# A change to a kernel

A Trainium2 kernel in raw Bass. Each change is traced through the code before it is run; then its result is given, and at the end why.

## The inputs

From the reference program:

~~~python
kernel_name = 'mk_macaron_d1_jaxref_r8_90a7e0'
_drawn_inputs = setup_inputs
def setup_inputs(seed: int=0):
    np.random.seed(seed)
    _w = jnp.asarray
    def _L0_attn_setup():
        import jax, jax.numpy as jnp
        import numpy as np
        N_HEAD = 16
        EPS = 1e-05
        ROPE_BASE = 10000.0
        key = jax.random.key(seed)
        ks = jax.random.split(key, 6)
        B, T, C = (2, 256, 128)
        s = 0.02
        return {'x': jax.random.normal(ks[0], (B, T, C), dtype=jnp.float32), 'wq': jax.random.normal(ks[1], (C, C), dtype=jnp.float32) * s, 'wk': jax.random.normal(ks[2], (C, C), dtype=jnp.float32) * s, 'wv': jax.random.normal(ks[3], (C, C), dtype=jnp.float32) * s, 'wproj': jax.random.normal(ks[4], (C, C), dtype=jnp.float32) * s, 'g_rms': jnp.ones((C // N_HEAD,), dtype=jnp.float32)}
    _L0_attn_in = _L0_attn_setup()
    def _L0_ffn_setup():
        import jax, jax.numpy as jnp
        import numpy as np
        D_MODEL, D_FF, N_EXP = (128, 512, 8)
        key = jax.random.key(seed)
        ks = jax.random.split(key, 8)
        s = lambda fan_in: 1.0 / np.sqrt(fan_in)
        x = jax.random.normal(ks[0], (4, 256, D_MODEL), dtype=jnp.float32)
        Wr = jax.random.uniform(ks[1], (N_EXP, D_MODEL), jnp.float32, -s(D_MODEL), s(D_MODEL))
        br = jax.random.uniform(ks[2], (N_EXP,), jnp.float32, -s(D_MODEL), s(D_MODEL))
        W1 = jax.random.uniform(ks[3], (N_EXP, D_FF, D_MODEL), jnp.float32, -s(D_MODEL), s(D_MODEL))
        b1 = jax.random.uniform(ks[4], (N_EXP, D_FF), jnp.float32, -s(D_MODEL), s(D_MODEL))
        W2 = jax.random.uniform(ks[5], (N_EXP, D_MODEL, D_FF), jnp.float32, -s(D_FF), s(D_FF))
        b2 = jax.random.uniform(ks[6], (N_EXP, D_MODEL), jnp.float32, -s(D_FF), s(D_FF))
        return {'x': x, 'Wr': Wr, 'br': br, 'W1': W1, 'b1': b1, 'W2': W2, 'b2': b2}
    _L0_ffn_in = _L0_ffn_setup()
    _d = {'L0_attn_x': _L0_attn_in['x'], 'L0_attn_wq': _L0_attn_in['wq'], 'L0_attn_wk': _L0_attn_in['wk'], 'L0_attn_wv': _L0_attn_in['wv'], 'L0_attn_wproj': _L0_attn_in['wproj'], 'L0_attn_g_rms': _L0_attn_in['g_rms'], 'L0_ffn_Wr': _L0_ffn_in['Wr'], 'L0_ffn_br': _L0_ffn_in['br'], 'L0_ffn_W1': _L0_ffn_in['W1'], 'L0_ffn_b1': _L0_ffn_in['b1'], 'L0_ffn_W2': _L0_ffn_in['W2'], 'L0_ffn_b2': _L0_ffn_in['b2']}
    _x0 = _d['L0_attn_x']
    _d['L0_attn_x'] = jax.random.normal(jax.random.fold_in(jax.random.key(seed), 1), (16, 256, 128), dtype=_x0.dtype)
    del _x0
    return _d
def setup_inputs(seed=0):
    import zlib
    import numpy as np
    out = dict(_drawn_inputs(seed))
    spreads = {'L0_attn_g_rms': (1.0, 0.6)}
    factors = {'L0_attn_wq': 6.196, 'L0_attn_wk': 8.0, 'L0_attn_wv': 5.443, 'L0_attn_wproj': 5.307}
    for name, (base, spread) in spreads.items():
        noise = np.random.default_rng([zlib.crc32(name.encode()), seed]).standard_normal(out[name].shape)
        drawn = base * np.exp(spread * noise) if base else spread * noise
        out[name] = jnp.asarray(drawn.astype(out[name].dtype))
    for name, factor in factors.items():
        out[name] = (out[name] * factor).astype(out[name].dtype)
    return out
~~~

## The kernel

This version passes the check below.

~~~python
import concourse.bass as bass
from concourse import mybir
from contextlib import ExitStack
import numpy as np
P = 128
SEQ_TILES = 2
N_SEQ = 16
N_TILES = N_SEQ * SEQ_TILES
T = SEQ_TILES * P
N_HEAD = 16
HD = P // N_HEAD
N_EXP = 8
D_FF = 512
FC = D_FF // P
EPS = 1e-5
S_TILES = N_TILES + N_EXP - 1
CH = 4
N_CHUNK = N_TILES // CH
GH = 4
N_GRP = N_HEAD // GH
SPLIT = 3 * HD
def program(nc, x, wqkvT, wpT, g_rms, wrT, br, w1T, b1, w2T, b2,
            ident, before, ones, expert_rank, tile_start, rope_cos, rope_sin, out):
    F32, F32R, I32 = mybir.dt.float32, mybir.dt.float32r, mybir.dt.int32
    ALU, ACT, AX = mybir.AluOpType, mybir.ActivationFunctionType, mybir.AxisListType.X
    ds = bass.ds
    sorted_x = nc.dram_tensor("sorted_x", [S_TILES * P, P], F32).ap()
    sorted_y = nc.dram_tensor("sorted_y", [S_TILES * P, P], F32).ap()
    x_tiles = x.rearrange("(j p) d -> p j d", p=P)
    out_tiles = out.rearrange("(j p) d -> p j d", p=P)
    sorted_x_tiles = sorted_x.rearrange("(t p) d -> p t d", p=P)
    sorted_y_tiles = sorted_y.rearrange("(t p) d -> p t d", p=P)
    ctx = ExitStack()
    with ctx:
        def sb(name, shape, dt=F32):
            return ctx.enter_context(nc.sbuf_tensor(name, shape, dt))
        def pb(name, shape=(P, 512), dt=F32):
            return ctx.enter_context(nc.psum_tensor(name, list(shape), dt))
        def sem(name):
            return ctx.enter_context(nc.semaphore(name))
        X = sb("X", [P, N_TILES, P])
        XN = sb("XN", [P, N_TILES, P])
        W1 = sb("W1", [P, N_EXP * D_FF])
        W2 = sb("W2", [P, N_EXP * D_FF])
        B1 = sb("B1", [P, N_EXP * D_FF])
        B2 = sb("B2", [P, N_EXP * P])
        Wqkv = sb("Wqkv", [P, 3 * P])
        Wp = sb("Wp", [P, P])
        Wr = sb("Wr", [P, N_EXP])
        Br = sb("Br", [P, N_EXP])
        I = sb("I", [P, P])
        Before = sb("Before", [P, P])
        Ones = sb("Ones", [P, P])
        Rank = sb("Rank", [P, N_EXP])
        Start = sb("Start", [1, S_TILES])
        G8 = sb("G8", [P, HD])
        Cos = sb("Cos", [P, SEQ_TILES, HD])
        Sin = sb("Sin", [P, SEQ_TILES, HD])
        RopeA = sb("RopeA", [P, SEQ_TILES, 2, HD])
        RopeB = sb("RopeB", [P, SEQ_TILES, 2, HD])
        St = sb("St", [P, N_TILES, 6])
        Mean = sb("Mean", [P, N_TILES])
        Dm = sb("Dm", [P, N_TILES])
        Var = sb("Var", [P, N_TILES])
        Std = sb("Std", [P, N_TILES])
        Rstd = sb("Rstd", [P, N_TILES])
        XnT = sb("XnT", [P, 2, CH * P])
        Lg = sb("Lg", [P, N_TILES, N_EXP])
        Hot = sb("Hot", [P, N_TILES, N_EXP])
        Seen = sb("Seen", [P, N_TILES, N_EXP])
        Mx = sb("Mx", [P, N_TILES])
        OneCol = sb("OneCol", [P, N_TILES])
        Base = sb("Base", [P, N_EXP])
        Pad = sb("Pad", [P, N_EXP])
        PadI = sb("PadI", [P, N_EXP], I32)
        End = sb("End", [P, N_EXP])
        SlotF = sb("SlotF", [P, N_TILES])
        SlotI = sb("SlotI", [P, N_TILES], I32)
        ExpC = sb("ExpC", [1, S_TILES, N_EXP])
        ExpF = sb("ExpF", [1, S_TILES])
        ExpI = sb("ExpI", [1, S_TILES], I32)
        Xs = sb("Xs", [P, 3, P])
        XsT = sb("XsT", [P, 3, P])
        Hs = sb("Hs", [P, 3, D_FF])
        HsT = sb("HsT", [P, 3, D_FF])
        Ys = sb("Ys", [P, 3, P])
        Qk = sb("Qk", [P, N_TILES, 2, P])
        V = sb("V", [P, N_TILES, P])
        Vg = sb("Vg", [P, N_GRP, SEQ_TILES, GH, 32])
        Sq = sb("Sq", [P, 2, SEQ_TILES, 2 * P])
        Ss = sb("Ss", [P, 2, SEQ_TILES * 2 * N_HEAD])
        Rr = sb("Rr", [P, 2, SEQ_TILES * 2 * N_HEAD])
        Nrm = sb("Nrm", [P, 2, SEQ_TILES, 2, P])
        Rot = sb("Rot", [P, 2, SEQ_TILES, 2, P])
        HiLo = sb("HiLo", [P, 2, SEQ_TILES, 2, GH, 4, HD], F32R)
        Zero = sb("Zero", [P, HD])
        Group = sb("Group", [P, 2, SEQ_TILES, 2, GH, HD])
        QkT = sb("QkT", [P, N_GRP, 2, T], F32R)
        Smax = sb("Smax", [P, N_GRP, GH, SEQ_TILES])
        Nmax = sb("Nmax", [P, N_GRP, SEQ_TILES, GH])
        NmaxT = sb("NmaxT", [GH, N_GRP, T], F32R)
        Pt = XN[:].rearrange("p (a h c x) d -> p a h c (x d)", a=2, h=GH, c=2)
        YuT = sb("YuT", [P, 2, T])
        Rden = sb("Rden", [P, SEQ_TILES, GH])
        Yn = sb("Yn", [P, SEQ_TILES, P])
        YnT = sb("YnT", [P, T])
        PS = pb("PS", [P, 8, 512])
        x_in = sem("x_in")
        route_in = sem("route_in")
        w_in = sem("w_in")
        pad_in = sem("pad_in")
        step_done = sem("step_done")
        stats_done = sem("stats_done")
        ss_sum = sem("ss_sum")
        rms_ready = sem("rms_ready")
        rotA_ready = sem("rotA_ready")
        tables_ready = sem("tables_ready")
        vg_ready = sem("vg_ready")
        ln_var = sem("ln_var")
        ln_std = sem("ln_std")
        xn_ready = sem("xn_ready")
        xnT_ps = sem("xnT_ps")
        xnT_ready = sem("xnT_ready")
        logits_ps = sem("logits_ps")
        totals_ready = sem("totals_ready")
        counts_ps = sem("counts_ps")
        slots_ready = sem("slots_ready")
        scattered = sem("scattered")
        xs_in = [sem(f"xs_in{u}") for u in range(3)]
        xsT_ps = sem("xsT_ps")
        xsT_ready = sem("xsT_ready")
        h_ps = sem("h_ps")
        h_ready = sem("h_ready")
        hT_ps = sem("hT_ps")
        hT_ready = sem("hT_ready")
        y_ps = sem("y_ps")
        y_ready = sem("y_ready")
        y_out = [sem(f"y_out{u}") for u in range(3)]
        gathered = [sem(f"gathered{c}") for c in range(N_CHUNK)]
        x_done = sem("x_done")
        stored = sem("stored")
        qkv_ps = sem("qkv_ps")
        sq_ready = sem("sq_ready")
        v_ready = sem("v_ready")
        ss_ready = sem("ss_ready")
        rms_std = sem("rms_std")
        nrm_ready = sem("nrm_ready")
        rotB_ready = sem("rotB_ready")
        qk_ready = sem("qk_ready")
        group_ready = sem("group_ready")
        hi_ready = sem("hi_ready")
        hilo_ready = sem("hilo_ready")
        qkT_ps = sem("qkT_ps")
        qkT_ready = sem("qkT_ready")
        max_in = [sem(f"max_in{g}") for g in range(N_GRP)]
        smax_ps = sem("smax_ps")
        smax_ready = sem("smax_ready")
        nmax_ready = sem("nmax_ready")
        nmaxT_ps = sem("nmaxT_ps")
        nmaxT_ready = sem("nmaxT_ready")
        score_ps = sem("score_ps")
        exp_ready = sem("exp_ready")
        yu_ps = sem("yu_ps")
        yu_ready = sem("yu_ready")
        yb_ps = sem("yb_ps")
        rden_ready = sem("rden_ready")
        yn_ready = sem("yn_ready")
        ynT_ps = sem("ynT_ps")
        ynT_ready = sem("ynT_ready")
        proj_ps = sem("proj_ps")
        x_attn = sem("x_attn")
        const_done = sem("const_done")
        block = ctx.enter_context(nc.Block())
        N_ALL = N_SEQ * N_GRP
        def after(n, first):
            return not (isinstance(n, int) and n < first)
        def attention(eng, step):
            def static(n):
                return lambda d: [(n + d, (n + d) % N_GRP, (n + d) // N_GRP)] if 0 <= n + d < N_ALL else []
            for n in range(-3, N_ALL + 4):
                step(static(n))
        N_STEP = S_TILES // 3
        @block.sync
        def _(sp):
            for c in range(4):
                a, b = c * N_TILES // 4, (c + 1) * N_TILES // 4
                sp.dma_start(X[:, a:b, :], x_tiles[:, a:b, :]).then_inc(x_in, 16)
            for dst, src in ((I, ident), (Wr, wrT), (Br, br.partition_broadcast(P)),
                             (Before, before), (Ones, ones), (Rank, expert_rank),
                             (Start, tile_start)):
                sp.dma_start(dst[:], src).then_inc(route_in, 16)
            for dst, src in ((W1, w1T), (W2, w2T), (B1, b1.partition_broadcast(P)),
                             (B2, b2.partition_broadcast(P)), (Wqkv, wqkvT), (Wp, wpT),
                             (G8, g_rms.partition_broadcast(P)), (Cos, rope_cos), (Sin, rope_sin)):
                sp.dma_start(dst[:], src).then_inc(w_in, 16)
            def experts(k):
                if k == 0:
                    sp.wait_ge(pad_in, 32)
                sp.wait_ge(scattered, 16 * N_TILES * (k + 1))
                def load(t, u, wait=True):
                    if wait:
                        sp.wait_ge(xsT_ps, k * S_TILES + t - 2)
                    sp.dma_start(Xs[:, u, :], sorted_x_tiles[:, ds(t, 1), :].squeeze(1)).then_inc(xs_in[u], 16)
                def store(t, u):
                    sp.wait_ge(y_ready, k * S_TILES + t + 1)
                    sp.dma_start(sorted_y_tiles[:, ds(t, 1), :].squeeze(1), Ys[:, u, :]).then_inc(y_out[u], 16)
                for u in range(3):
                    load(u, u, wait=False)
                with sp.Fori(1, N_STEP) as i:
                    for u in range(3):
                        load(3 * i + u, u)
                        store(3 * i + (u - 3), u)
                for u in range(3):
                    store(S_TILES - 3 + u, u)
            experts(0)
            def step(at):
                for m, g, b in at(2):
                    sp.wait_ge(nmaxT_ready, m + 1)
                    sp.dma_start(QkT[SPLIT:P:32, g, 0, :].bitcast(F32), NmaxT[:, g, :].bitcast(F32)).then_inc(max_in[g], 16)
            attention(sp, step)
            experts(1)
            for c in range(N_CHUNK):
                sp.wait_ge(x_done, N_CHUNK + c + 1)
                sp.dma_start(out_tiles[:, CH * c:CH * c + CH, :], X[:, CH * c:CH * c + CH, :]).then_inc(stored, 16)
            sp.wait_ge(stored, 16 * N_CHUNK)
        @block.gpsimd
        def _(pool):
            pool.dma_start(sorted_x[0:N_TILES * P, :], x).then_inc(pad_in, 16)
            pool.dma_start(sorted_x[N_TILES * P:S_TILES * P, :], x[0:(S_TILES - N_TILES) * P, :]).then_inc(pad_in, 16)
            nc.gpsimd.memset(HiLo[:, :, :, :, :, 3, :].bitcast(F32), 0.0).then_inc(const_done, 1)
            nc.gpsimd.memset(Vg[:], 0.0).then_inc(const_done, 1)
            pool.wait_ge(const_done, 2)
            nc.gpsimd.memset(Vg[:, :, :, :, HD:HD + 1], 1.0).then_inc(const_done, 1)
            nc.gpsimd.memset(HiLo[:, :, :, 1, :, 3, 0:1].bitcast(F32), 1.0).then_inc(const_done, 1)
            nc.gpsimd.memset(Zero[:], 0.0).then_inc(const_done, 1)
            pool.wait_ge(const_done, 5)
            def scatter(k):
                pool.wait_ge(slots_ready, k + 1)
                if k == 0:
                    pool.wait_ge(pad_in, 32)
                pool.wait_ge(xn_ready, [N_CHUNK, 3 * N_CHUNK][k])
                for j in range(N_TILES):
                    pool.indirect_dma_start(
                        sorted_x, bass.IndirectOffsetOnAxis(ap=SlotI[:, j:j + 1], axis=0),
                        XN[:, j, :], None).then_inc(scattered, 16)
            def gather(k):
                for u in range(3):
                    pool.wait_ge(y_out[u], 16 * N_STEP * (k + 1))
                for j in range(N_TILES):
                    pool.indirect_dma_start(
                        XN[:, j, :], None, sorted_y,
                        bass.IndirectOffsetOnAxis(ap=SlotI[:, j:j + 1], axis=0)).then_inc(gathered[j // CH], 16)
            scatter(0)
            pool.wait_ge(scattered, 16 * N_TILES)
            gather(0)
            pool.wait_ge(tables_ready, 1)
            with pool.Fori(0, N_SEQ // 2) as i:
                for par in range(2):
                    b = 2 * i + par
                    pool.wait_ge(nrm_ready, b + 1)
                    rot = Rot[:, par].rearrange("p t q (h s d) -> p (t q) h s d", s=2, d=HD // 2)
                    nrm = Nrm[:, par].rearrange("p t q (h s d) -> p (t q) h s d", s=2, d=HD // 2)
                    tab = RopeB[:].rearrange("p t q (s d) -> p (t q) s d", s=2)
                    for s in range(2):
                        last = nc.gpsimd.tensor_tensor(
                            rot[:, :, :, s, :], nrm[:, :, :, 1 - s, :],
                            tab[:, :, s, :].unsqueeze(2).to_broadcast([P, 2 * SEQ_TILES, N_HEAD, HD // 2]), ALU.mult)
                    last.then_inc(rotB_ready, 1)
            pool.wait_ge(qk_ready, N_SEQ)
            pool.wait_ge(v_ready, N_SEQ)
            def split(m, g, b):
                hl, src = HiLo[:, g % 2], Group[:, g % 2]
                wide = [P, SEQ_TILES, GH, HD]
                nc.gpsimd.tensor_copy(src, Qk[:, ds(SEQ_TILES * b, SEQ_TILES), :, GH * HD * g:GH * HD * (g + 1)]
                                      .rearrange("p t q (h d) -> p t q h d", d=HD)).then_inc(group_ready, 1)
                pool.wait_ge(group_ready, m + 1)
                if after(m, 2):
                    pool.wait_ge(qkT_ps, 2 * m - 2)
                for qk, hi in ((0, 0), (0, 2), (1, 0), (1, 1)):
                    last = nc.gpsimd.tensor_tensor(hl[:, :, qk, :, hi, :], src[:, :, qk],
                                                   Zero[:].unsqueeze(1).unsqueeze(1).to_broadcast(wide), ALU.add)
                last.then_inc(hi_ready, 1)
                if after(m, 1):
                    pool.wait_ge(hilo_ready, m)
                if after(m, 7):
                    pool.wait_ge(yu_ps, m - 6)
                pool.wait_ge(hi_ready, m + 1)
                for qk, lo in ((0, 1), (1, 2)):
                    last = nc.gpsimd.tensor_tensor(hl[:, :, qk, :, lo, :], src[:, :, qk],
                                                   hl[:, :, qk, :, 0, :].bitcast(F32), ALU.subtract)
                last.then_inc(hilo_ready, 1)
            def v_group(n, g, b):
                if isinstance(n, int) and n >= 4:
                    pool.wait_ge(yu_ps, n - 3)
                nc.gpsimd.tensor_copy(Vg[:, g, :, :, 0:HD],
                                      V[:, ds(SEQ_TILES * b, SEQ_TILES), GH * HD * g:GH * HD * (g + 1)]
                                      .rearrange("p t (h d) -> p t h d", d=HD)).then_inc(vg_ready, 1)
            def step(at):
                for m in at(3):
                    split(*m)
                for n in at(0):
                    v_group(*n)
            attention(pool, step)
            scatter(1)
            pool.wait_ge(scattered, 32 * N_TILES)
            gather(1)
        @block.tensor
        def _(pe):
            pe.wait_ge(route_in, 16 * 7)
            def transpose_chunk(c, base):
                n = base + c
                pe.wait_ge(xn_ready, n + 1)
                if n >= 2:
                    pe.wait_ge(xnT_ready, n - 1)
                for u in range(CH):
                    last = nc.tensor.transpose(PS[:, c % 2, u * P:(u + 1) * P], XN[:, CH * c + u, :], I[:])
                last.then_inc(xnT_ps, 1)
            def route(k):
                base = 2 * N_CHUNK * k
                for c in range(N_CHUNK + 1):
                    if c < N_CHUNK:
                        transpose_chunk(c, base)
                    if c >= 1:
                        pe.wait_ge(xnT_ready, base + c)
                        for u in range(CH):
                            j = CH * (c - 1) + u
                            last = nc.tensor.matmul(PS[:, 2, j * N_EXP:(j + 1) * N_EXP],
                                                    XnT[:, (c - 1) % 2, u * P:(u + 1) * P], Wr[:],
                                                    start=True, stop=True)
                        last.then_inc(logits_ps, 1)
                pe.wait_ge(totals_ready, k + 1)
                tot = Seen[:, N_TILES - 1, :]
                nc.tensor.matmul(PS[:, 3, 0:N_EXP], Before[:], tot, start=True, stop=True)
                nc.tensor.matmul(PS[:, 3, N_EXP:2 * N_EXP], Ones[:], tot, start=True, stop=True).then_inc(counts_ps, 1)
            def experts(k):
                K0 = k * S_TILES
                def x_transpose(t, u, third):
                    pe.wait_ge(xs_in[u], 16 * (k * N_STEP + 1) + 16 * third)
                    if later(t, 1):
                        pe.wait_ge(xsT_ready, K0 + t)
                    nc.tensor.transpose(PS[:, 0, 0:P], Xs[:, u, :], I[:]).then_inc(xsT_ps, 1)
                def up(t, u):
                    e = pe.value_load(ExpI[0:1, ds(t, 1)], min_val=0, max_val=N_EXP - 1)
                    pe.wait_ge(xsT_ready, K0 + t + 1)
                    if later(t, 3):
                        pe.wait_ge(h_ready, K0 + t - 2)
                    nc.tensor.matmul(PS[:, 1 + u, :], XsT[:, u, :], W1[:, ds(e * D_FF, D_FF)],
                                     start=True, stop=True).then_inc(h_ps, 1)
                def h_transpose(t, u):
                    pe.wait_ge(h_ready, K0 + t + 1)
                    if later(t, 3):
                        pe.wait_ge(hT_ready, K0 + t - 2)
                    for c in range(FC):
                        last = nc.tensor.transpose(PS[:, 4 + u, c * P:(c + 1) * P],
                                                   Hs[:, u, c * P:(c + 1) * P], I[:])
                    last.then_inc(hT_ps, 1)
                def down(t, u):
                    e = pe.value_load(ExpI[0:1, ds(t, 1)], min_val=0, max_val=N_EXP - 1)
                    pe.wait_ge(hT_ready, K0 + t + 1)
                    if later(t, 1):
                        pe.wait_ge(y_ready, K0 + t)
                    for c in range(FC):
                        last = nc.tensor.matmul(PS[:, 7, 0:P], HsT[:, u, c * P:(c + 1) * P],
                                                W2[:, ds(e * D_FF + c * P, P)], start=(c == 0), stop=(c == FC - 1))
                    last.then_inc(y_ps, 1)
                def later(t, lag):
                    return not (isinstance(t, int) and K0 + t < lag)
                if k == 0:
                    pe.wait_ge(w_in, 16 * 9)
                pe.wait_ge(slots_ready, k + 1)
                def step(s, u, third, static):
                    if not static or 0 <= s - 1 < S_TILES:
                        up(s - 1, (u - 1) % 3)
                    if not static or 0 <= s - 3 < S_TILES:
                        down(s - 3, u)
                    if not static or 0 <= s - 2 < S_TILES:
                        h_transpose(s - 2, (u - 2) % 3)
                    if not static or s < S_TILES:
                        x_transpose(s, u, third)
                for s in range(S_TILES + 3):
                    step(s, s % 3, s // 3, True)
            route(0)
            experts(0)
            for c in range(N_CHUNK + 1):
                if c < N_CHUNK:
                    transpose_chunk(c, N_CHUNK)
                if c >= 1:
                    pe.wait_ge(xnT_ready, N_CHUNK + c)
                    for half in range(2):
                        b = 2 * (c - 1) + half
                        if b >= 2:
                            pe.wait_ge(nrm_ready, b - 1)
                            pe.wait_ge(v_ready, b - 1)
                        for tt in range(SEQ_TILES):
                            u = SEQ_TILES * half + tt
                            last = nc.tensor.matmul(PS[:, 2 + u, 0:3 * P],
                                                    XnT[:, (c - 1) % 2, u * P:(u + 1) * P], Wqkv[:],
                                                    start=True, stop=True)
                        last.then_inc(qkv_ps, 1)
            def qk_transpose(m, g, b):
                pe.wait_ge(hilo_ready, m + 1)
                for qk in range(2):
                    if after(m, 1):
                        pe.wait_ge(smax_ready, 4 * m - 1 + qk)
                    elif qk == 0:
                        pe.wait_ge(xnT_ready, 2 * N_CHUNK)
                    for tt in range(SEQ_TILES):
                        v = HiLo[:, g % 2, tt, qk].bitcast(F32).rearrange("p h s d -> p (h s d)")
                        last = nc.tensor.transpose(PS[:, qk, tt * P:(tt + 1) * P], v, I[:])
                    last.then_inc(qkT_ps, 1)
            def max_scores(m, g, b, h):
                if h == 0:
                    pe.wait_ge(qkT_ready, 2 * m + 2)
                if h >= 2:
                    pe.wait_ge(smax_ready, 4 * m + h - 1)
                rows = slice(32 * h, 32 * h + SPLIT)
                for tt in range(SEQ_TILES):
                    last = nc.tensor.matmul(PS[:, h % 2, tt * T:(tt + 1) * T], QkT[rows, g, 0, tt * P:(tt + 1) * P],
                                            QkT[rows, g, 1, :], start=True, stop=True)
                last.then_inc(smax_ps, 1)
            def max_transpose(m, g, b):
                pe.wait_ge(nmax_ready, m + 1)
                if 1 <= m <= N_GRP:
                    pe.wait_ge(nmaxT_ready, m)
                elif m > N_GRP and (g in (2, 3) or b < 2):
                    pe.wait_ge(yn_ready, m - 4)
                elif b >= 2 and g == 0:
                    pe.wait_ge(ynT_ready, b - 1)
                elif b >= 2:
                    pe.wait_ge(x_attn, b - 1)
                for tt in range(SEQ_TILES):
                    last = nc.tensor.transpose(PS[0:GH, 7, tt * P:(tt + 1) * P], Nmax[:, g, tt, :], I[:])
                last.then_inc(nmaxT_ps, 1)
            def scores(n, g, b, pair):
                if pair == 0:
                    pe.wait_ge(max_in[g], 16 * b + 16)
                if after(n, 1):
                    pe.wait_ge(exp_ready, 2 * n + pair - 1)
                for c in range(SEQ_TILES):
                    for h in (2 * pair, 2 * pair + 1):
                        rows = slice(32 * h, 32 * h + SPLIT + 1)
                        last = nc.tensor.matmul(PS[:, 2 + h, c * T:(c + 1) * T], QkT[rows, g, 1, c * P:(c + 1) * P],
                                                QkT[rows, g, 0, :], start=True, stop=True)
                last.then_inc(score_ps, 1)
            def values(n, g, b):
                pe.wait_ge(exp_ready, 2 * n + 2)
                pe.wait_ge(vg_ready, n + 1)
                if after(n, 1):
                    pe.wait_ge(yu_ready, n)
                for c in range(SEQ_TILES):
                    for h in range(GH):
                        last = nc.tensor.matmul(PS[32 * h:32 * h + 32, 6, 0:T], Vg[:, g, c, h, :],
                                                Pt[:, g % 2, h, c, :], start=(c == 0), stop=(c == SEQ_TILES - 1))
                last.then_inc(yu_ps, 1)
            def y_transpose(n, g, b):
                pe.wait_ge(yu_ready, n + 1)
                if not isinstance(n, int) or n + 4 < N_ALL:
                    pe.wait_ge(nmaxT_ready, n + 5)
                elif g == 0:
                    pe.wait_ge(ynT_ready, b)
                elif g == 1:
                    pe.wait_ge(x_attn, b)
                else:
                    pe.wait_ge(yn_ready, n)
                for tt in range(SEQ_TILES):
                    last = nc.tensor.transpose(PS[:, 7, tt * P:(tt + 1) * P], YuT[:, g % 2, tt * P:(tt + 1) * P], I[:])
                last.then_inc(yb_ps, 1)
            def yn_transpose(b):
                pe.wait_ge(yn_ready, 4 * b + 4)
                for tt in range(SEQ_TILES):
                    last = nc.tensor.transpose(PS[:, 7, tt * P:(tt + 1) * P], Yn[:, tt, :], I[:])
                last.then_inc(ynT_ps, 1)
            def project(n, b):
                pe.wait_ge(ynT_ready, b + 1)
                if not isinstance(n, int) or n - 3 < N_SEQ * N_GRP:
                    pe.wait_ge(yn_ready, n - 2)
                for tt in range(SEQ_TILES):
                    last = nc.tensor.matmul(PS[:, 7, tt * P:(tt + 1) * P], YnT[:, tt * P:(tt + 1) * P], Wp[:],
                                            start=True, stop=True)
                last.then_inc(proj_ps, 1)
            def step(at):
                for n in at(0):
                    scores(*n, 0)
                    scores(*n, 1)
                for m in at(3):
                    qk_transpose(*m)
                for n, g, b in at(-3):
                    if g == 3:
                        yn_transpose(b)
                for n, g, b in at(-4):
                    if g == 3:
                        project(n + 4, b)
                for m in at(2):
                    max_transpose(*m)
                for n in at(-1):
                    values(*n)
                for m in at(3):
                    max_scores(*m, 0)
                    max_scores(*m, 1)
                for n in at(-2):
                    y_transpose(*n)
                for m in at(3):
                    max_scores(*m, 2)
                    max_scores(*m, 3)
            attention(pe, step)
            route(1)
            experts(1)
        @block.scalar
        def _(act):
            def copy(dst, src):
                return nc.scalar.activation(dst, src, ACT.Copy)
            def normalise_and_transpose(f):
                act.wait_ge(ln_var, f + 1)
                nc.scalar.activation(Std[:], Var[:], ACT.Sqrt).then_inc(ln_std, 1)
                for c in range(N_CHUNK):
                    n = f * N_CHUNK + c
                    act.wait_ge(xnT_ps, n + 1)
                    if c >= 2:
                        if f == 1:
                            act.wait_ge(qkv_ps, 2 * (c - 1))
                        else:
                            act.wait_ge(logits_ps, (f // 2) * N_CHUNK + c - 1)
                    copy(XnT[:, c % 2, :], PS[:, c % 2, :]).then_inc(xnT_ready, 1)
                    if f == 1:
                        for b in (2 * c - 2, 2 * c - 1):
                            if b >= 0:
                                squares(b)
                            if b >= 1:
                                deviation(b - 1)
                if f == 1:
                    for b in (N_SEQ - 2, N_SEQ - 1):
                        squares(b)
                        deviation(b - 1)
                    deviation(N_SEQ - 1)
            def squares(b):
                act.wait_ge(qkv_ps, b + 1)
                if b >= 2:
                    act.wait_ge(ss_sum, b - 1)
                src = PS[:, 2 + 2 * (b % 2):4 + 2 * (b % 2), :]
                nc.scalar.activation(Sq[:, b % 2], src[:, :, 0:2 * P], ACT.Square).then_inc(sq_ready, 1)
                copy(V[:, SEQ_TILES * b:SEQ_TILES * b + SEQ_TILES, :], src[:, :, 2 * P:3 * P]).then_inc(v_ready, 1)
            def deviation(b):
                act.wait_ge(ss_ready, b + 1)
                nc.scalar.activation(Rr[:, b % 2], Ss[:, b % 2], ACT.Sqrt).then_inc(rms_std, 1)
            def experts(k):
                K0 = k * S_TILES
                def later(t, lag):
                    return not (isinstance(t, int) and K0 + t < lag)
                def x_evacuate(t, u):
                    act.wait_ge(xsT_ps, K0 + t + 1)
                    if later(t, 3):
                        act.wait_ge(h_ps, K0 + t - 2)
                    copy(XsT[:, u, :], PS[:, 0, 0:P]).then_inc(xsT_ready, 1)
                def relu(t, u):
                    act.wait_ge(hT_ps, K0 + t + 1)
                    if later(t, 3):
                        act.wait_ge(y_ps, K0 + t - 2)
                    nc.scalar.activation(HsT[:, u, :], PS[:, 4 + u, :], ACT.Relu).then_inc(hT_ready, 1)
                def step(s, u, static):
                    if not static or 0 <= s - 2 < S_TILES:
                        relu(s - 2, (u - 2) % 3)
                    if not static or s < S_TILES:
                        x_evacuate(s, u)
                for s in range(S_TILES + 2):
                    step(s, s % 3, True)
            normalise_and_transpose(0)
            experts(0)
            normalise_and_transpose(1)
            def step(at):
                def exps(n, g, pair):
                    act.wait_ge(score_ps, 2 * n + pair + 1)
                    if pair == 0 and after(n, 2):
                        act.wait_ge(yu_ps, n - 1)
                    nc.scalar.activation(Pt[:, g % 2, 2 * pair:2 * pair + 2, :, :].rearrange("p h c t -> p (h c t)"),
                                         PS[:, 2 + 2 * pair:4 + 2 * pair, :].rearrange("p h t -> p (h t)"),
                                         ACT.Exp).then_inc(exp_ready, 1)
                for n, g, b in at(0):
                    exps(n, g, 0)
                for m, g, b in at(3):
                    for qk in range(2):
                        act.wait_ge(qkT_ps, 2 * m + 1 + qk)
                        if qk == 0 and after(m, 4):
                            act.wait_ge(score_ps, 2 * (m - 3))
                        copy(QkT[:, g, qk, :], PS[:, qk, 0:T]).then_inc(qkT_ready, 1)
                for n, g, b in at(0):
                    exps(n, g, 1)
                for n, g, b in at(-3):
                    if g == 3:
                        act.wait_ge(ynT_ps, b + 1)
                        if after(b, 1):
                            act.wait_ge(proj_ps, b)
                        copy(YnT[:], PS[:, 7, 0:T]).then_inc(ynT_ready, 1)
                for m, g, b in at(2):
                    act.wait_ge(nmaxT_ps, m + 1)
                    nc.scalar.activation(NmaxT[:, g, :], PS[0:GH, 7, 0:T], ACT.Copy, bias=1.0).then_inc(nmaxT_ready, 1)
                for n, g, b in at(-1):
                    act.wait_ge(yu_ps, n + 1)
                    if after(n, 2):
                        act.wait_ge(yb_ps, n - 1)
                    copy(YuT[:, g % 2, :], PS[:, 6, 0:T]).then_inc(yu_ready, 1)
            attention(act, step)
            normalise_and_transpose(2)
            experts(1)
        @block.vector
        def _(dve):
            def link(ins):
                links[0] += 1
                ins.then_inc(step_done, 1)
                dve.wait_ge(step_done, links[0])
            links = [0]
            tt_, ts_ = nc.vector.tensor_tensor, nc.vector.tensor_scalar
            def layernorm(f):
                with dve.Fori(0, N_CHUNK) as c:
                    for u in range(CH):
                        last = nc.vector.bn_stats(St[:, ds(CH * c + u, 1), :].squeeze(1), X[:, ds(CH * c + u, 1), :].squeeze(1))
                    last.then_inc(stats_done, 1)
                dve.wait_ge(stats_done, N_CHUNK * (f + 1))
                tt_(Mean[:], St[:, :, 1], St[:, :, 4], ALU.add)
                tt_(Dm[:], St[:, :, 1], St[:, :, 4], ALU.subtract)
                link(tt_(Var[:], St[:, :, 2], St[:, :, 5], ALU.add))
                ts_(Mean[:], Mean[:], 0.5, None, ALU.mult)
                link(tt_(Dm[:], Dm[:], Dm[:], ALU.mult))
                link(nc.vector.scalar_tensor_tensor(out=Var[:], in0=Dm[:], scalar=P / 4.0, in1=Var[:],
                                                    op0=ALU.mult, op1=ALU.add))
                ts_(Var[:], Var[:], 1.0 / P, EPS, ALU.mult, ALU.add).then_inc(ln_var, 1)
                dve.wait_ge(ln_std, f + 1)
                link(nc.vector.reciprocal(Rstd[:], Std[:]))
                with dve.Fori(0, N_CHUNK) as c:
                    for u in range(CH):
                        j = ds(CH * c + u, 1)
                        last = ts_(XN[:, j, :].squeeze(1), X[:, j, :].squeeze(1), Mean[:, j], Rstd[:, j],
                                   ALU.subtract, ALU.mult)
                    last.then_inc(xn_ready, 1)
            def route(k):
                shape = [P, N_TILES, N_EXP]
                over_tiles = lambda a: a.unsqueeze(1).to_broadcast(shape)
                over_experts = lambda a: a.unsqueeze(2).to_broadcast(shape)
                dve.wait_ge(logits_ps, N_CHUNK * (k + 1))
                logits = PS[:, 2, 0:N_TILES * N_EXP].rearrange("p (j e) -> p j e", e=N_EXP)
                link(tt_(Lg[:], logits, over_tiles(Br[:]), ALU.add))
                link(nc.vector.tensor_reduce(Mx[:], Lg[:], AX, ALU.max))
                link(tt_(Hot[:], Lg[:], over_experts(Mx[:]), ALU.is_ge))
                link(tt_(Lg[:], Hot[:], over_tiles(Rank[:]), ALU.mult))
                link(nc.vector.tensor_reduce(Mx[:], Lg[:], AX, ALU.max))
                link(tt_(Hot[:], over_tiles(Rank[:]), over_experts(Mx[:]), ALU.is_equal))
                for e in range(N_EXP):
                    last = nc.vector.tensor_tensor_scan(Seen[:, :, e], OneCol[:], Hot[:, :, e], 0.0, ALU.mult, ALU.add)
                last.then_inc(totals_ready, 1)
                dve.wait_ge(counts_ps, k + 1)
                link(ts_(PadI[:], PS[:, 3, N_EXP:2 * N_EXP], float(P - 1), None, ALU.add))
                shift = P.bit_length() - 1
                link(ts_(PadI[:], PadI[:], shift, shift, ALU.logical_shift_right, ALU.logical_shift_left))
                link(nc.vector.tensor_copy(Pad[:], PadI[:]))
                link(nc.vector.tensor_tensor_scan(End[:], OneCol[:, 0:N_EXP], Pad[:], 0.0, ALU.mult, ALU.add))
                link(tt_(Base[:], End[:], Pad[:], ALU.subtract))
                link(tt_(Base[:], Base[:], PS[:, 3, 0:N_EXP], ALU.add))
                link(tt_(Seen[:], Seen[:], over_tiles(Base[:]), ALU.add))
                link(tt_(Seen[:], Seen[:], Hot[:], ALU.mult))
                link(nc.vector.tensor_reduce(SlotF[:], Seen[:], AX, ALU.add))
                ts_(SlotI[:], SlotF[:], -1.0, None, ALU.add)
                shape_t = [1, S_TILES, N_EXP]
                link(tt_(ExpC[:], End[0:1, :].unsqueeze(1).to_broadcast(shape_t),
                         Start[:].unsqueeze(2).to_broadcast(shape_t), ALU.is_le))
                link(nc.vector.tensor_reduce(ExpF[:], ExpC[:], AX, ALU.add))
                ts_(ExpI[:], ExpF[:], float(N_EXP - 1), None, ALU.min).then_inc(slots_ready, 1)
            def experts(k):
                K0 = k * S_TILES
                def later(t, lag):
                    return not (isinstance(t, int) and K0 + t < lag)
                def hidden(t, u):
                    e = dve.value_load(ExpI[0:1, ds(t, 1)], min_val=0, max_val=N_EXP - 1)
                    dve.wait_ge(h_ps, K0 + t + 1)
                    if later(t, 3):
                        dve.wait_ge(hT_ps, K0 + t - 2)
                    tt_(Hs[:, u, :], PS[:, 1 + u, :], B1[:, ds(e * D_FF, D_FF)], ALU.add).then_inc(h_ready, 1)
                def output(t, u, third):
                    e = dve.value_load(ExpI[0:1, ds(t, 1)], min_val=0, max_val=N_EXP - 1)
                    dve.wait_ge(y_ps, K0 + t + 1)
                    if later(t, 3):
                        dve.wait_ge(y_out[u], 16 * (k * N_STEP) + 16 * third)
                    tt_(Ys[:, u, :], PS[:, 7, 0:P], B2[:, ds(e * P, P)], ALU.add).then_inc(y_ready, 1)
                def step(s, u, third, static):
                    if not static or 0 <= s - 1 < S_TILES:
                        hidden(s - 1, (u - 1) % 3)
                    if not static or 0 <= s - 3 < S_TILES:
                        output(s - 3, u, third)
                if k == 0:
                    dve.wait_ge(w_in, 16 * 9)
                dve.wait_ge(slots_ready, k + 1)
                for s in range(S_TILES + 3):
                    step(s, s % 3, max(s // 3 - 1, 0), True)
            def residual(k):
                for c in range(N_CHUNK):
                    dve.wait_ge(gathered[c], 16 * CH * (k + 1))
                    xs = X[:, CH * c:CH * (c + 1), :]
                    nc.vector.scalar_tensor_tensor(out=xs, in0=XN[:, CH * c:CH * (c + 1), :], scalar=0.5, in1=xs,
                                                   op0=ALU.mult, op1=ALU.add).then_inc(x_done, 1)
            link(nc.vector.memset(OneCol[:], 1.0))
            dve.wait_ge(x_in, 16 * 4)
            layernorm(0)
            dve.wait_ge(route_in, 16 * 7)
            route(0)
            experts(0)
            half = HD // 2
            for qk in range(2):
                scale = HD ** -0.5 if qk == 0 else 1.0
                for a, c in ((0, half), (half, 0)):
                    wide = [P, SEQ_TILES, half]
                    g_same = G8[:, a:a + half].unsqueeze(1).to_broadcast(wide)
                    g_swap = G8[:, c:c + half].unsqueeze(1).to_broadcast(wide)
                    nc.vector.scalar_tensor_tensor(out=RopeA[:, :, qk, a:a + half], in0=Cos[:, :, a:a + half],
                                                   scalar=scale, in1=g_same, op0=ALU.mult, op1=ALU.mult)
                    last = nc.vector.scalar_tensor_tensor(out=RopeB[:, :, qk, a:a + half], in0=Sin[:, :, a:a + half],
                                                          scalar=scale, in1=g_swap, op0=ALU.mult, op1=ALU.mult)
            last.then_inc(tables_ready, 1)
            dve.wait_ge(tables_ready, 1)
            residual(0)
            dve.wait_ge(x_done, N_CHUNK)
            layernorm(1)
            def sums(b, par):
                dve.wait_ge(sq_ready, b + 1)
                if not (isinstance(b, int) and b < 2):
                    dve.wait_ge(rms_std, b - 1)
                nc.vector.tensor_reduce(Ss[:, par], Sq[:, par].rearrange("p t (n d) -> p (t n) d", d=HD),
                                        AX, ALU.add).then_inc(ss_sum, 1)
                dve.wait_ge(ss_sum, b + 1)
                ts_(Ss[:, par], Ss[:, par], 1.0 / HD, EPS, ALU.mult, ALU.add).then_inc(ss_ready, 1)
            def normalise(b, par):
                dve.wait_ge(rms_std, b + 1)
                nc.vector.reciprocal(Rr[:, par], Rr[:, par]).then_inc(rms_ready, 1)
                dve.wait_ge(rms_ready, b + 1)
                if not (isinstance(b, int) and b < 2):
                    dve.wait_ge(rotB_ready, b - 1)
                for tt in range(SEQ_TILES):
                    n = 2 * N_HEAD
                    last = tt_(Nrm[:, par, tt].rearrange("p q (h d) -> p (q h) d", d=HD),
                               PS[:, 2 + 2 * par + tt, 0:2 * P].rearrange("p (n d) -> p n d", d=HD),
                               Rr[:, par, n * tt:n * tt + n].unsqueeze(2).to_broadcast([P, n, HD]), ALU.mult)
                last.then_inc(nrm_ready, 1)
            def rotate(b, par):
                dst = Qk[:, ds(SEQ_TILES * b, SEQ_TILES)].rearrange("p t q (h d) -> p (t q) h d", d=HD)
                dve.wait_ge(nrm_ready, b + 1)
                tt_(dst, Nrm[:, par].rearrange("p t q (h d) -> p (t q) h d", d=HD),
                    RopeA[:].rearrange("p t q d -> p (t q) d").unsqueeze(2).to_broadcast([P, 2 * SEQ_TILES, N_HEAD, HD]),
                    ALU.mult).then_inc(rotA_ready, 1)
                dve.wait_ge(rotA_ready, b + 1)
                dve.wait_ge(rotB_ready, b + 1)
                tt_(Qk[:, ds(SEQ_TILES * b, SEQ_TILES)], Qk[:, ds(SEQ_TILES * b, SEQ_TILES)], Rot[:, par],
                    ALU.add).then_inc(qk_ready, 1)
            def qk_step(s, par, static):
                if not static or s < N_SEQ:
                    sums(s, par)
                if not static or 0 <= s - 1 < N_SEQ:
                    normalise(s - 1, 1 - par)
                if not static or 0 <= s - 2 < N_SEQ:
                    rotate(s - 2, par)
            for s in range(2):
                qk_step(s, s, True)
            with dve.Fori(1, N_SEQ // 2) as i:
                for par in range(2):
                    qk_step(2 * i + par, par, False)
            for s in range(N_SEQ, N_SEQ + 2):
                qk_step(s, s % 2, True)
            def step(at):
                def maxima(m, g, heads):
                    for h in heads:
                        dve.wait_ge(smax_ps, 4 * m + h + 1)
                        nc.vector.tensor_reduce(Smax[:, g, h, :], PS[:, h % 2, :].rearrange("p (t s) -> p t s", s=T),
                                                AX, ALU.max).then_inc(smax_ready, 1)
                for n, g, b in at(-4):
                    if g == 3:
                        dve.wait_ge(proj_ps, b + 1)
                        xs = X[:, SEQ_TILES * b:SEQ_TILES * (b + 1), :]
                        tt_(xs, PS[:, 7, 0:T].rearrange("p (t d) -> p t d", d=P), xs, ALU.add).then_inc(x_attn, 1)
                for m, g, b in at(3):
                    maxima(m, g, (0, 1))
                for n, g, b in at(-2):
                    dve.wait_ge(yb_ps, n + 1)
                    yb = PS[:, 7, 0:T].rearrange("p (t h r) -> p t h r", t=SEQ_TILES, r=32)
                    nc.vector.reciprocal(Rden[:], yb[:, :, :, HD]).then_inc(rden_ready, 1)
                    dve.wait_ge(rden_ready, n + 1)
                    if g == 0 and after(b, 1):
                        dve.wait_ge(ynT_ps, b)
                    tt_(Yn[:, :, GH * HD * g:GH * HD * (g + 1)].rearrange("p t (h d) -> p t h d", d=HD),
                        yb[:, :, :, 0:HD], Rden[:].unsqueeze(3).to_broadcast([P, SEQ_TILES, GH, HD]),
                        ALU.mult).then_inc(yn_ready, 1)
                for m, g, b in at(3):
                    maxima(m, g, (2, 3))
                    dve.wait_ge(smax_ready, 4 * m + 4)
                    if after(m, 4):
                        dve.wait_ge(nmaxT_ps, m - 3)
                    ts_(Nmax[:, g].rearrange("p t h -> p h t"), Smax[:, g], 1.0, -1.0, ALU.add, ALU.mult)\
                        .then_inc(nmax_ready, 1)
            attention(dve, step)
            dve.wait_ge(x_attn, N_SEQ)
            layernorm(2)
            route(1)
            experts(1)
            residual(1)
def kernel(**inputs):
    import concourse.bacc as bacc
    from concourse.bass_utils import run_bass_kernel_spmd
    def lay(a):
        return np.ascontiguousarray(a)
    a = {n.replace("L0_attn_", "").replace("L0_ffn_", ""): np.asarray(v) for n, v in inputs.items()}
    inv_freq = (1.0 / np.float32(10000.0) ** (np.arange(0, HD, 2, dtype=np.float32) / np.float32(HD))).astype(np.float32)
    freqs = np.outer(np.arange(T, dtype=np.float32), inv_freq).astype(np.float32)
    def bf16(v):
        import ml_dtypes
        return v.astype(ml_dtypes.bfloat16).astype(np.float32).reshape(SEQ_TILES, P, HD // 2).transpose(1, 0, 2)
    cos, sin = bf16(np.cos(freqs)), bf16(np.sin(freqs))
    row = np.arange(P)
    arrays = {
        "x": lay(a["x"].reshape(N_TILES * P, P)),
        "wqkvT": lay(np.concatenate([a["wq"].T, a["wk"].T, a["wv"].T], 1)),
        "wpT": lay(a["wproj"].T),
        "g_rms": lay(a["g_rms"]),
        "wrT": lay(a["Wr"].T),
        "br": lay(a["br"]),
        "w1T": lay(a["W1"].transpose(2, 0, 1).reshape(P, N_EXP * D_FF)),
        "b1": lay(a["b1"].reshape(N_EXP * D_FF)),
        "w2T": lay(a["W2"].reshape(N_EXP, P, FC, P).transpose(3, 0, 2, 1).reshape(P, N_EXP * D_FF)),
        "b2": lay(a["b2"].reshape(N_EXP * P)),
        "ident": np.eye(P, dtype=np.float32),
        "before": (row[:, None] < row[None, :]).astype(np.float32),
        "ones": np.ones((P, P), np.float32),
        "expert_rank": np.tile(N_EXP - np.arange(N_EXP, dtype=np.float32), (P, 1)),
        "tile_start": (P * np.arange(S_TILES, dtype=np.float32))[None, :],
        "rope_cos": lay(np.concatenate([cos, cos], -1)),
        "rope_sin": lay(np.concatenate([sin, -sin], -1)),
    }
    nc = bacc.Bacc("TRN2", target_bir_lowering=False, num_devices=1)
    args = [nc.dram_tensor(n, v.shape, mybir.dt.from_np(v.dtype), kind="ExternalInput").ap() for n, v in arrays.items()]
    out = nc.dram_tensor("out", (N_TILES * P, P), mybir.dt.float32, kind="ExternalOutput").ap()
    program(nc, *args, out)
    r = run_bass_kernel_spmd(nc, [arrays], core_ids=[0])
    return r.results[0]["out"].reshape(N_SEQ, T, P)
~~~

## The check

Each version is built for the chip and then run in the instruction-level simulator with its race detector on. The run must end, and the outputs must be finite and agree with the reference within bounds. A version can fail by a data race, a semaphore race, a deadlock, NaN or inf, wrong values, a read of memory that it has not written, or a refusal by the build. The simulator fills memory that was never written with NaN and refuses most reads of bytes that still belong to an earlier tile.

## Change 1, to the kernel above

~~~diff
--- before.py
+++ after.py
@@ -480,8 +480,9 @@
                 last.then_inc(proj_ps, 1)
             def step(at):
                 for n in at(0):
-                    scores(*n, 0)
                     scores(*n, 1)
+                for m in at(2):
+                    max_transpose(*m)
                 for m in at(3):
                     qk_transpose(*m)
                 for n, g, b in at(-3):
@@ -490,8 +491,6 @@
                 for n, g, b in at(-4):
                     if g == 3:
                         project(n + 4, b)
-                for m in at(2):
-                    max_transpose(*m)
                 for n in at(-1):
                     values(*n)
                 for m in at(3):
@@ -499,6 +498,8 @@
                     max_scores(*m, 1)
                 for n in at(-2):
                     y_transpose(*n)
+                for n in at(1):
+                    scores(*n, 0)
                 for m in at(3):
                     max_scores(*m, 2)
                     max_scores(*m, 3)
@@ -575,14 +576,6 @@
                                          PS[:, 2 + 2 * pair:4 + 2 * pair, :].rearrange("p h t -> p (h t)"),
                                          ACT.Exp).then_inc(exp_ready, 1)
                 for n, g, b in at(0):
-                    exps(n, g, 0)
-                for m, g, b in at(3):
-                    for qk in range(2):
-                        act.wait_ge(qkT_ps, 2 * m + 1 + qk)
-                        if qk == 0 and after(m, 4):
-                            act.wait_ge(score_ps, 2 * (m - 3))
-                        copy(QkT[:, g, qk, :], PS[:, qk, 0:T]).then_inc(qkT_ready, 1)
-                for n, g, b in at(0):
                     exps(n, g, 1)
                 for n, g, b in at(-3):
                     if g == 3:
@@ -593,11 +586,19 @@
                 for m, g, b in at(2):
                     act.wait_ge(nmaxT_ps, m + 1)
                     nc.scalar.activation(NmaxT[:, g, :], PS[0:GH, 7, 0:T], ACT.Copy, bias=1.0).then_inc(nmaxT_ready, 1)
+                for m, g, b in at(3):
+                    for qk in range(2):
+                        act.wait_ge(qkT_ps, 2 * m + 1 + qk)
+                        if qk == 0 and after(m, 4):
+                            act.wait_ge(score_ps, 2 * (m - 3))
+                        copy(QkT[:, g, qk, :], PS[:, qk, 0:T]).then_inc(qkT_ready, 1)
                 for n, g, b in at(-1):
                     act.wait_ge(yu_ps, n + 1)
                     if after(n, 2):
                         act.wait_ge(yb_ps, n - 1)
                     copy(YuT[:, g % 2, :], PS[:, 6, 0:T]).then_inc(yu_ready, 1)
+                for n, g, b in at(1):
+                    exps(n, g, 0)
             attention(act, step)
             normalise_and_transpose(2)
             experts(1)
~~~

### Trace

1. Hunks, in order.
   - PE, first hunk: `scores(*n, 0)` leaves the head of the step, and `max_transpose` at(2) (PSUM bank 7, `nmax_ready`, `nmaxT_ps`) moves up, ahead of `qk_transpose`, `yn_transpose` and `project`.
   - PE, second: the old `max_transpose` place, after `project`, is removed.
   - PE, third: `scores(*n, 0)` returns as at(1), after `y_transpose` (banks 2 and 3, `max_in`, `exp_ready`, `score_ps`).
   - ACT, first: `exps(n, g, 0)` and the `QkT` copies leave the head.
   - ACT, second: the `QkT` copies (banks 0 and 1) return after the `NmaxT` copy.
   - ACT, second too: `exps(n, g, 0)` returns as at(1), last in the step (`Pt`, `exp_ready`).

2. Do the `score_ps` and `exp_ready` numbers still name the same work? Step -1 issues scores(0,0), step 0 issues scores(0,1) then scores(1,0), and step 63 issues (63,1) with at(1) empty. The sequence is still (0,0),(0,1),(1,0), and the exps follow it. For n=5 pair 0, `exp_ready >= 9` is exps(4,0), which frees banks 2 and 3; pair 1 waits for 10, exps(4,1). The numbering holds.

3. Is the max row present for the early scores? scores(n+1,0) in step n waits on `max_in[g]`, `16 * b + 16`. SP sends item n+1 in its step n-1, after `nmaxT_ready >= n+2`, which ACT gives in step n-1. For item 0, PE transposes in step -2 and scores in step -1. That wait is met without a later PE instruction.

4. Can exps(n+1,0) overwrite `Pt` still in use? It writes half (n+1)%2, last read by values(n-1). Its guard becomes `yu_ps >= n`, exactly values(n-1), which PE issues earlier in step n. The guard closes it.

5. Do the later `QkT` copies hurt? In step n the item is n+3, with guard `score_ps >= 2n`, so scores(n-1,1) has completed; that item shares g. max_scores(n+3,0) waits `qkT_ready >= 2n+8`, and ACT reaches those copies after `NmaxT` of n+2, whose transpose PE now issues earlier. No cycle arises from this pair alone.

6. Bank 7 is the shared resource of `max_transpose`, `yn_transpose`, `project` and `y_transpose`. Steps up to 5: m=1..4 wait `nmaxT_ready >= m`; m=5,6,7 (steps 3,4,5) wait `yn_ready >= 1,2,3`. DVE gives yn_ready 3 for item 2 in step 4, before PE needs it in step 5. y_transpose(n-2) waits `nmaxT_ready >= n+3`, which is item n+2. These steps advance, with neither `yn_transpose` nor `project` in them.

7. Step 6. PE issues scores(6,1), then max_transpose(m=8), with g=0, b=2. The first branch `1 <= m <= N_GRP` is false. The second needs g in (2,3) or b<2, also false. The third applies: `pe.wait_ge(ynT_ready, b - 1)`, so `ynT_ready >= 1`.
   Who raises it? Only ACT: `copy(YnT[:], PS[:, 7, 0:T]).then_inc(ynT_ready, 1)`, after `act.wait_ge(ynT_ps, b + 1)` with b=0, so `ynT_ps >= 1`. Only `yn_transpose` raises that.
   When is yn_transpose(0) issued? at(-3) with g==3 gives n-3=3, hence step 6. Before the change it preceded max_transpose(8); now it follows it on the same PE stream. PE waits for ACT's copy, ACT waits for a transpose behind PE's wait. This is a cycle.

8. Could an earlier increment satisfy it? `ynT_ready` has that single incrementer, and the expert and route phases do not touch it. Item 3 is the first with g==3, so both counts are 0 at step 6. PE completes matmuls in program order and cannot pass its own semaphore wait; the Trainium skill describes only LDWEIGHTS being pulled ahead. The cycle stands on every schedule.

9. Remaining place: if step 6 were passed, `project` in step 7 would follow max_transpose(9) in bank 7. But m=9 has g=1, b=2 and waits `x_attn >= 1`, raised by DVE only after `proj_ps >= 1`, from that later `project`. This is a second cycle of the same form. Also, neither `yn_transpose` nor `project` waits for the `NmaxT` read of the transpose now ahead of it, so overwritten maxima or a race would lie behind, but execution does not reach them.

10. Forecast: steps -3 to 5 keep their guards. The certain first fault is PE blocked at max_transpose(8) on `ynT_ready >= 1` while ACT is blocked on `ynT_ps >= 1`. DVE, Pool and SP then run dry behind them. The bank 7 overwrites rank lower, being beyond the stop. A deadlock is expected.

Verdict before the run: it deadlocks (chance of passing: 2 in 100).

### Result

The version deadlocked.

~~~text
DeadlockException: Deadlock detected!
simulate(): machine quiescent with 18 timeline(s) still parked — deadlock:
  core 0 I-10762: parked on SemWait { wait: SyncWait { sync_type: semaphore, id: 174, ant_name: Some("ynT_ps"), wait_mode: sem_ge_imm, wait_value: Some(1), wait_reg: None }, receive_overhead_ns: 8 }
  core 0 I-13911: parked on SemWait { wait: SyncWait { sync_type: semaphore, id: 162, ant_name: Some("smax_ps"), wait_mode: sem_ge_imm, wait_value: Some(37), wait_reg: None }, receive_overhead_ns: 7 }
  core 0 I-155: parked on SemWait { wait: SyncWait { sync_type: semaphore, id: 166, ant_name: Some("nmaxT_ready"), wait_mode: sem_ge_imm, wait_value: Some(9), wait_reg: None }, receive_overhead_ns: 0 }
  core 0 I-4781: parked on SemWait { wait: SyncWait { sync_type: semaphore, id: 175, ant_name: Some("ynT_ready"), wait_mode: sem_ge_imm, wait_value: Some(1), wait_reg: None }, receive_overhead_ns: 29 }
[cut]
~~~

## Trying a fix

Step 7 found this: ACT holds at `ynT_ps` 1, PE at `ynT_ready` 1. Step 6 also explains DVE's `smax_ps` 37 (m=9, h=0) and SP's `nmaxT_ready` 9 (m=8). Returning `max_transpose` behind `project` also removes step 9's cycle and restores bank 7's order.

~~~diff
--- before.py
+++ after.py
@@ -482,6 +482,4 @@
                 for n in at(0):
                     scores(*n, 1)
-                for m in at(2):
-                    max_transpose(*m)
                 for m in at(3):
                     qk_transpose(*m)
@@ -492,4 +490,6 @@
                     if g == 3:
                         project(n + 4, b)
+                for m in at(2):
+                    max_transpose(*m)
                 for n in at(-1):
                     values(*n)
~~~

`yn_transpose` now precedes the wait for `ynT_ready`, and `project` the wait for `x_attn`, so both cycles open. PE's bank 7 order again matches ACT's YnT, NmaxT order. The early `scores` and `exps` and the late `QkT` copies stay; their guards `exp_ready >= 2n+1`, `yu_ps >= n` and `score_ps >= 2n` name work issued earlier. The remaining risk is a race in later steps that the deadlock hid, which the recount makes unlikely. Chance of passing: 93 in 100.

The patched version passed the check.

The pass confirms that the cycle is gone and that the early `scores(*n, 0)` and `exps(n, g, 0)` and the late `QkT` copies run cleanly together, though none was tested alone; the patched version was not run on a chip. The patch cures the fault by call order, without a new wait. It gives up the early `max_transpose`. The cause's "Step 6" is the kernel's step, not the trace's. By the code there is another place to mend: moving `yn_transpose` and `project` up ahead of the early `max_transpose` would open both cycles and keep the bank 7 order, with the early call kept. That version was not run.

## Why change 1 failed

A wait must not precede, on its own queue, the instruction that its incrementer needs. The rule comes from the code and the message. Before the change, `yn_transpose` and `project` stood before `max_transpose` on PE, so the same waits on `ynT_ready` and `x_attn` could be met. A chip would hang too, since the hang page of the Trainium skill names unsatisfiable semaphore waits as a cause.

The trace in hindsight. The forecast was right. Step 7 decided it, by finding the only incrementer of `ynT_ready` and placing `yn_transpose(0)` behind PE's wait; step 8 excluded an earlier increment.

Step 9's second cycle, on `x_attn` at m=9, and the bank 7 overwrites were not run, because execution stops first. The patched version has neither: `project` again precedes `max_transpose`, and `y_transpose` waits for `nmaxT_ready` before bank 7 is written again.

Steps 2 to 4 fit the patched version, which keeps the early `scores(*n, 0)` and `exps(n, g, 0)`. Step 5 fits it too in its guards, its counts and ACT's order: the `QkT` copies still follow the `NmaxT` copy. Only the transpose for that copy is no longer issued ahead of `qk_transpose`, and the pass shows that the order needs no such head start.

To carry over. When a call moves up within one engine's step, evaluate each branch of its waits at the first trip that takes it, and follow the incrementer back: nothing it needs may stand later on the moved call's own queue.
